# First full version of a hand-synchronised two-layer kernel: id-routed expert layer and top-2 MoE with a shared expert, using float32r hi/lo matmuls and a 56-step pipeline over five engines

A Trainium2 kernel in raw Bass, reviewed for correctness before it was run.

## The reference

~~~python
import numpy as np
import jax
import jax.numpy as jnp
def _softmax(x, axis=-1):
    return jax.nn.softmax(x, axis=axis)
def _gelu(x):
    return jax.nn.gelu(x, approximate=True)
def _silu(x):
    return jax.nn.silu(x)
def _sigmoid(x):
    return jax.nn.sigmoid(x)
def _layernorm(x, axis=-1, eps=1e-05):
    m = jnp.mean(x, axis=axis, keepdims=True)
    v = jnp.var(x, axis=axis, keepdims=True)
    return (x - m) / jnp.sqrt(v + eps)
def _scatter_add(tgt, idx, src, axis=0):
    return tgt.at[idx].add(src)
def _segment_sum(src, seg, n):
    return jax.ops.segment_sum(src, seg, n)
kernel_name = 'mk_xattn_ffn_d1_seqx_r8_2b48e6'
def setup_inputs(seed: int=0):
    np.random.seed(seed)
    _w = jnp.asarray
    def _rec_inputs():
        import jax
        import jax.numpy as jnp
        _rk = jax.random.key(seed)
        x = -0.000125 + 0.9999 * jax.random.normal(jax.random.fold_in(_rk, 1), (4, 256, 256), jnp.float32)
        _lenS = 256 - jax.random.randint(jax.random.fold_in(_rk, 7), (4,), 0, max(1, 256 // 4) + 1, jnp.int32)
        _lenS2 = 256 - jax.random.randint(jax.random.fold_in(_rk, 8), (4,), 0, max(1, 256 // 4) + 1, jnp.int32)
        itok_BxS_13_99985 = jax.random.randint(jax.random.fold_in(_rk, 11), (4, 256), 13, 99986, jnp.int32)
        _ctx_2048P = jax.random.normal(jax.random.fold_in(_rk, 12), (4, 16, 256), jnp.float32)
        _ctx_2048c = jax.random.dirichlet(jax.random.fold_in(_rk, 512), 0.3 * jnp.ones((16,), jnp.float32), (4, 256))
        _ctx_2048t = jnp.einsum('bsk,bkd->bsd', _ctx_2048c, _ctx_2048P)
        _ctx_2048t = _ctx_2048t * jax.lax.rsqrt(jnp.mean(jnp.square(_ctx_2048t)) + 1e-12) * 0.953939
        ctx_2048 = 6.82029e-06 + 0.0200006 * (_ctx_2048t + 0.3 * jax.random.normal(jax.random.fold_in(_rk, 612), (4, 256, 256), jnp.float32))
        return (x, itok_BxS_13_99985, ctx_2048)
    x, itok_BxS_13_99985, ctx_2048 = _rec_inputs()
    def _L0_xattn_setup():
        import jax, jax.numpy as jnp
        import numpy as np
        B, S, D = (4, 512, 256)
        E = 4
        F = 1024 // E
        VOCAB = 12500
        key = jax.random.key(seed)
        k1, k2, k3, k4, k5 = jax.random.split(key, 5)
        hidden_states = jax.random.normal(k1, (B, S, D), dtype=jnp.float32)
        token_ids = jax.random.randint(k2, (B, S), 0, VOCAB, dtype=jnp.int64)
        Wg = jax.random.normal(k3, (E, F, D), dtype=jnp.float32) * 0.02
        Wu = jax.random.normal(k4, (E, F, D), dtype=jnp.float32) * 0.02
        Wd = jax.random.normal(k5, (E, D, F), dtype=jnp.float32) * 0.02
        return {'hidden_states': hidden_states, 'token_ids': token_ids, 'Wg': Wg, 'Wu': Wu, 'Wd': Wd}
    _L0_xattn_all = _L0_xattn_setup()
    _L0_xattn_in = {k: v for k, v in _L0_xattn_all.items() if k in ()}
    del _L0_xattn_all
    def _L0_ffn_setup():
        import jax, jax.numpy as jnp
        import numpy as np
        B, T, C = (2, 128, 256)
        E, TOPK = (8, 2)
        F_MOE = 176
        F_SHARED = 704
        key = jax.random.key(seed)
        ks = jax.random.split(key, 9)
        s = 0.02
        return {'x': jax.random.normal(ks[0], (B, T, C), dtype=jnp.float32), 'gate_w': jax.random.normal(ks[1], (E, C), dtype=jnp.float32) * s, 'expert_fc1': jax.random.normal(ks[2], (E, F_MOE, C), dtype=jnp.float32) * s, 'expert_fc2': jax.random.normal(ks[3], (E, F_MOE, C), dtype=jnp.float32) * s, 'expert_proj': jax.random.normal(ks[4], (E, C, F_MOE), dtype=jnp.float32) * s, 'shared_fc1': jax.random.normal(ks[5], (F_SHARED, C), dtype=jnp.float32) * s, 'shared_fc2': jax.random.normal(ks[6], (F_SHARED, C), dtype=jnp.float32) * s, 'shared_proj': jax.random.normal(ks[7], (C, F_SHARED), dtype=jnp.float32) * s, 'shared_gate_w': jax.random.normal(ks[8], (1, C), dtype=jnp.float32) * s}
    _L0_ffn_all = _L0_ffn_setup()
    _L0_ffn_in = {k: v for k, v in _L0_ffn_all.items() if k in ('gate_w', 'expert_fc1', 'expert_fc2', 'expert_proj', 'shared_fc1', 'shared_fc2', 'shared_proj', 'shared_gate_w')}
    del _L0_ffn_all
    return {'x': x, 'itok_BxS_13_99985': itok_BxS_13_99985, 'ctx_2048': ctx_2048, 'L0_ffn_gate_w': _L0_ffn_in['gate_w'], 'L0_ffn_expert_fc1': _L0_ffn_in['expert_fc1'], 'L0_ffn_expert_fc2': _L0_ffn_in['expert_fc2'], 'L0_ffn_expert_proj': _L0_ffn_in['expert_proj'], 'L0_ffn_shared_fc1': _L0_ffn_in['shared_fc1'], 'L0_ffn_shared_fc2': _L0_ffn_in['shared_fc2'], 'L0_ffn_shared_proj': _L0_ffn_in['shared_proj'], 'L0_ffn_shared_gate_w': _L0_ffn_in['shared_gate_w']}
def reference(x, itok_BxS_13_99985, ctx_2048, L0_ffn_gate_w, L0_ffn_expert_fc1, L0_ffn_expert_fc2, L0_ffn_expert_proj, L0_ffn_shared_fc1, L0_ffn_shared_fc2, L0_ffn_shared_proj, L0_ffn_shared_gate_w):
    import jax
    import jax.numpy as jnp
    def _L0_xattn_ref(hidden_states, token_ids, Wg, Wu, Wd):
        import jax, jax.numpy as jnp
        import numpy as np
        B, S, D = (4, 512, 256)
        E = 4
        F = 1024 // E
        VOCAB = 12500
        tokens_per_expert = VOCAB // E
        tid = jnp.clip(token_ids, 0, VOCAB - 1)
        expert_ids = jnp.minimum(tid // tokens_per_expert, E - 1)
        out = jnp.zeros_like(hidden_states)
        for e in range(E):
            g = jax.nn.silu(jnp.einsum('bsd,fd->bsf', hidden_states, Wg[e]))
            u = jnp.einsum('bsd,fd->bsf', hidden_states, Wu[e])
            y = jnp.einsum('bsf,df->bsd', g * u, Wd[e])
            out = jnp.where((expert_ids == e)[..., None], y, out)
        return out
    def _L0_ffn_ref(x, gate_w, expert_fc1, expert_fc2, expert_proj, shared_fc1, shared_fc2, shared_proj, shared_gate_w):
        import jax, jax.numpy as jnp
        import numpy as np
        B, T, C = (2, 128, 256)
        E, TOPK = (8, 2)
        F_MOE = 176
        F_SHARED = 704
        b, t, c = x.shape
        xf = x.reshape(-1, c)
        n = xf.shape[0]
        router = xf @ gate_w.T
        probs = jax.nn.softmax(router.astype(jnp.float32), axis=1).astype(x.dtype)
        top_p, top_i = jax.lax.top_k(probs, TOPK)
        combine = jnp.zeros((n, E), dtype=x.dtype).at[jnp.arange(n)[:, None], top_i].set(top_p)
        h1 = jnp.einsum('nc,efc->enf', xf, expert_fc1)
        h2 = jnp.einsum('nc,efc->enf', xf, expert_fc2)
        h = jax.nn.silu(h1) * h2
        out_e = jnp.einsum('enf,ecf->enc', h, expert_proj)
        y = jnp.einsum('ne,enc->nc', combine, out_e)
        s1 = xf @ shared_fc1.T
        s2 = xf @ shared_fc2.T
        shared = jax.nn.silu(s1) * s2 @ shared_proj.T
        y = y + jax.nn.sigmoid(xf @ shared_gate_w.T) * shared
        return y.reshape(b, t, c)
    x = x + _L0_xattn_ref(_layernorm(x, axis=-1), itok_BxS_13_99985, ctx_2048, ctx_2048, ctx_2048)
    x = x + _L0_ffn_ref(_layernorm(x, axis=-1), L0_ffn_gate_w, L0_ffn_expert_fc1, L0_ffn_expert_fc2, L0_ffn_expert_proj, L0_ffn_shared_fc1, L0_ffn_shared_fc2, L0_ffn_shared_proj, L0_ffn_shared_gate_w)
    return x
_drawn_inputs = setup_inputs
def setup_inputs(seed=0):
    import zlib
    import numpy as np
    out = dict(_drawn_inputs(seed))
    spreads = {}
    factors = {'L0_ffn_gate_w': 8.0,
     'L0_ffn_expert_fc1': 8.0,
     'L0_ffn_expert_fc2': 8.0,
     'L0_ffn_expert_proj': 8.0,
     'L0_ffn_shared_fc1': 3.984,
     'L0_ffn_shared_fc2': 3.964,
     'L0_ffn_shared_proj': 3.954,
     'L0_ffn_shared_gate_w': 8.0}
    for name, (base, spread) in spreads.items():
        noise = np.random.default_rng([zlib.crc32(name.encode()), seed]).standard_normal(out[name].shape)
        drawn = base * np.exp(spread * noise) if base else spread * noise
        out[name] = jnp.asarray(drawn.astype(out[name].dtype))
    for name, factor in factors.items():
        out[name] = (out[name] * factor).astype(out[name].dtype)
    return out
~~~

## The kernel

A first version; none has passed the check yet.

The kernel runs both layers on one core in raw Bass. Tokens stay resident in `xs`, are normalised and transposed half by half, then pass through 50 feed-forward units whose up-projection, activation, split and down-projection are pipelined with `LAG = 2`. Each fp32 matmul that goes through `three` becomes three float32r matmuls on rounded high parts and residual low parts. Weights stream through a three-slot `stage` ring, and explicit semaphores link the sync, scalar, vector, gpsimd and tensor programs.

~~~python
from contextlib import ExitStack
import concourse.bass as bass
from concourse import mybir
ALU = mybir.AluOpType
ACT = mybir.ActivationFunctionType
AX = mybir.AxisListType
F32 = mybir.dt.float32
F32R = mybir.dt.float32r
BF16 = mybir.dt.bfloat16
I32 = mybir.dt.int32
U32 = mybir.dt.uint32
P = 128
D = 256
KD = D // P
TOK = 1024
NT = TOK // P
HALF = 512
TH = HALF // P
E1 = 4
F1 = 256
VOCAB = 12500
E2 = 8
F2 = 176
FS = 704
NJ1 = E1 * F1 // P
NJX = E2 * F2 // P
NJS = -(-FS // P)
NJ2 = NJX + NJS
WT = 3 * D
GW = 16
NG = 10
EPS = 1e-5
LAG = 2
NSTAGE = 3
def schedule():
    h1 = [("u1", 0, j) for j in range(NJ1)], [("u1", 1, j) for j in range(NJ1)]
    sh = [("us", 0, j) for j in range(NJS)], [("us", 1, j) for j in range(NJS)]
    ex = [("ux", 0, j) for j in range(NJX)], [("ux", 1, j) for j in range(NJX)]
    return ([("t", 0, 0), ("t", 0, 1)] + h1[0] + h1[1][:6] + [("t", 1, 0)] + h1[1][6:]
            + sh[0][:5] + [("t", 1, 1), ("r", 0, 0)] + sh[0][5:] + sh[1][:4] + [("c", 0, 0)] + sh[1][4:]
            + ex[0] + ex[1])
STEPS = schedule()
UNITS = [i for i, s in enumerate(STEPS) if s[0][0] == "u"]
T_STEPS = [i for i, s in enumerate(STEPS) if s[0] == "t"]
LAST_OF_GROUP = {"u1": NJ1 - 1, "us": NJS - 1, "ux": NJX - 1}
def downs_after(i):
    n = len(STEPS)
    if i < n - 1:
        return [u for u, s in enumerate(UNITS) if s + LAG == i]
    return [u for u, s in enumerate(UNITS) if s + LAG >= i]
def ends_group(u):
    kind, _, j = STEPS[UNITS[u]]
    return j == LAST_OF_GROUP[kind]
def group_of(u):
    return sum(ends_group(v) for v in range(u))
def first_of_group(u):
    return STEPS[UNITS[u]][2] == 0
def units_until(i):
    return sum(s < i for s in UNITS)
def t_index(i):
    return sum(s[0] == "t" for s in STEPS[:i])
def program(nc, x, ids, ctx_t, w2, gate, out):
    with ExitStack() as ctx:
        def sb(name, shape, dt):
            return ctx.enter_context(nc.sbuf_tensor(name, shape, dt))
        def sem(name):
            return ctx.enter_context(nc.semaphore(name))
        w1_hi = sb("w1_hi", [P, E1, KD, F1], F32R)
        w1_lo = sb("w1_lo", [P, E1, KD, F1], F32R)
        w2_hi = sb("w2_hi", [P, NJ2, WT], F32R)
        w2_lo = sb("w2_lo", [P, NJ2, WT], F32R)
        g_raw = sb("g_raw", [P, KD, NG], F32)
        g_hi = sb("g_hi", [P, KD, NG], F32R)
        g_lo = sb("g_lo", [P, KD, NG], F32R)
        stage = sb("stage", [P, NSTAGE, WT], F32)
        xs = sb("xs", [P, NT, D], F32)
        xn = sb("xn", [P, TH, D], F32)
        xt_hi = sb("xt_hi", [P, KD, TOK], F32R)
        xt_lo = sb("xt_lo", [P, KD, TOK], F32R)
        idb = sb("idb", [P, HALF], I32)
        eid = sb("eid", [P, HALF], BF16)
        mask = sb("mask", [P, E1, TOK], BF16)
        work = sb("work", [P, 6, HALF], F32)
        sg = work[:, 0:2]
        sm = work[:, 2:4]
        hf = work[:, 4:6]
        h_hi = sb("h_hi", [P, 3, HALF], F32R)
        h_lo = sb("h_lo", [P, 3, HALF], F32R)
        ident = sb("ident", [P, P], F32)
        iota8 = sb("iota8", [P, E2], F32)
        sel_f = work[0:E2].rearrange("e a b -> e (a b)")[:, 0:NJX * P]
        sel = sb("sel", [E2, NJX * P], F32R)
        half_neg = sb("half_neg", [P, TH], F32)
        st = sb("st", [P, NT, 6], F32)
        mv = sb("mv", [P, NT, 2], F32)
        ve = sb("ve", [P, NT], F32)
        rstd = sb("rstd", [P, NT], F32)
        nmr = sb("nmr", [P, NT], F32)
        mx = sb("mx", [P, NT], F32)
        lg = sb("lg", [P, NT, E2], F32)
        ee = sb("ee", [P, NT, E2], F32)
        eg = sb("eg", [P, NT], F32)
        gs = sb("gs", [P, NT], F32)
        es = sb("es", [P, NT], F32)
        m8 = sb("m8", [P, NT, 8], F32)
        i8 = sb("i8", [P, NT, 8], U32)
        i8f = sb("i8f", [P, NT, 8], F32)
        comb = sb("comb", [P, NT, E2], F32)
        ct_hi = sb("ct_hi", [E2, TOK], F32R)
        ct_lo = sb("ct_lo", [E2, TOK], F32R)
        slot = [[ctx.enter_context(nc.psum_tensor(f"slot{i}_{b}", [P, HALF], F32)) for b in range(3)]
                for i in range(2)]
        yb = [ctx.enter_context(nc.psum_tensor(f"y{b}", [P, 2, D], F32)) for b in range(TH // 2)]
        x_in = sem("x_in")
        g_in = sem("g_in")
        ids_in = [sem(f"ids_in{h}") for h in range(2)]
        stage_in = [sem(f"stage_in{i}") for i in range(NSTAGE)]
        consts = sem("consts")
        sel_ok = sem("sel_ok")
        stage_free = sem("stage_free")
        whi_ok = sem("whi_ok")
        ghi_ok = sem("ghi_ok")
        g_ok = sem("g_ok")
        ids_used = sem("ids_used")
        mask_ok = sem("mask_ok")
        ve_ok = sem("ve_ok")
        rstd_ok = sem("rstd_ok")
        nmr_ok = sem("nmr_ok")
        xn_ok = sem("xn_ok")
        z_ok = sem("z_ok")
        drained = sem("drained")
        thi_ok = sem("thi_ok")
        silu_ok = sem("silu_ok")
        sm_ok = sem("sm_ok")
        hhi_ok = sem("hhi_ok")
        hlo_ok = sem("hlo_ok")
        down_ok = sem("down_ok")
        y_free = sem("y_free")
        lg_ok = sem("lg_ok")
        exp_ok = sem("exp_ok")
        comb_ok = sem("comb_ok")
        cthi_ok = sem("cthi_ok")
        chain = sem("chain")
        out_ok = sem("out_ok")
        stored = sem("stored")
        xf = x.rearrange("(t p) d -> p t d", p=P)
        of = out.rearrange("(t p) d -> p t d", p=P)
        NC1 = E1
        W2_ORDER = [NJX + j for j in range(NJS)] + list(range(NJX))
        NSTG = NC1 + NJ2
        def w2_ready(kind, j):
            tile = NJX + j if kind == "us" else j
            return NC1 + W2_ORDER.index(tile) + 1
        def stage_views(n):
            if n < NC1:
                raw = stage[:, n % NSTAGE, 0:KD * F1].rearrange("p (k f) -> p k f", k=KD)
                return raw, w1_hi[:, n], w1_lo[:, n]
            j = W2_ORDER[n - NC1]
            return stage[:, n % NSTAGE, 0:WT], w2_hi[:, j], w2_lo[:, j]
        block = ctx.enter_context(nc.Block())
        @block.sync
        def _(sp):
            for h in range(2):
                sp.dma_start(xs[:, TH * h:TH * h + TH], xf[:, TH * h:TH * h + TH]).then_inc(x_in, 16)
            for n in range(NSTG):
                if n >= NSTAGE:
                    sp.wait_ge(stage_free, n - NSTAGE + 1)
                if n < NC1:
                    src, dst = ctx_t[:, n], stage_views(n)[0]
                else:
                    src, dst = w2[W2_ORDER[n - NC1]], stage[:, n % NSTAGE, 0:WT]
                sp.dma_start(dst, src).then_inc(stage_in[n % NSTAGE], 16)
                if n == 1:
                    sp.dma_start(idb[:], ids[0:HALF].partition_broadcast(P)).then_inc(ids_in[0], 16)
                    sp.dma_start(g_raw[:], gate).then_inc(g_in, 16)
                if n == NSTAGE:
                    sp.wait_ge(ids_used, 1)
                    sp.dma_start(idb[:], ids[HALF:TOK].partition_broadcast(P)).then_inc(ids_in[1], 16)
            for t in range(NT):
                sp.wait_ge(out_ok, t + 1)
                sp.dma_start(of[:, t], xs[:, t]).then_inc(stored, 16)
            sp.wait_ge(stored, 16 * NT)
        @block.gpsimd
        def _(pool):
            nc.gpsimd.memset(half_neg[:], -0.5)
            nc.gpsimd.memset(ident[:], 0.0)
            nc.gpsimd.memset(sel_f, 1.0)
            nc.gpsimd.iota(iota8[:], pattern=[[1, E2]], base=0, channel_multiplier=0,
                           allow_small_or_imprecise_dtypes=True).then_inc(consts, 1)
            pool.wait_ge(consts, 1)
            nc.gpsimd.affine_select(out=ident[:], in_=ident[:], compare_op=ALU.not_equal, fill=1.0,
                                    base=0, pattern=[[-1, P]], channel_multiplier=1).then_inc(consts, 1)
            nc.gpsimd.affine_select(out=sel_f, in_=sel_f, compare_op=ALU.is_ge, fill=0.0, base=0,
                                    pattern=[[1, NJX * P]], channel_multiplier=-F2).then_inc(sel_ok, 1)
            pool.wait_ge(sel_ok, 1)
            nc.gpsimd.affine_select(out=sel_f, in_=sel_f, compare_op=ALU.is_gt, fill=0.0, base=F2,
                                    pattern=[[-1, NJX * P]], channel_multiplier=F2).then_inc(sel_ok, 1)
            pool.wait_ge(sel_ok, 2)
            nc.gpsimd.tensor_copy(sel[:], sel_f).then_inc(sel_ok, 1)
            def rstds(n):
                t = TH * (n % 2)
                pool.wait_ge(ve_ok, n + 1)
                nc.gpsimd.tensor_tensor(rstd[:, t:t + TH], ve[:, t:t + TH], half_neg[:],
                                        ALU.pow).then_inc(rstd_ok, 1)
            def split_lo(n):
                raw, hi, lo = stage_views(n)
                pool.wait_ge(whi_ok, n + 1)
                nc.gpsimd.tensor_tensor(lo, raw, hi.bitcast(F32), ALU.subtract).then_inc(stage_free, 1)
            rstds(0)
            rstds(1)
            done = 0
            for _ in range(2):
                split_lo(done)
                done += 1
            n_norm = 2
            u = 0
            for i, (kind, h, j) in enumerate(STEPS):
                if kind == "u1":
                    pool.wait_ge(silu_ok, u + 1)
                    pool.wait_ge(mask_ok, h + 1)
                    if u >= 2:
                        pool.wait_ge(drained, UNITS[u - 2] + 1)
                    nc.gpsimd.tensor_tensor(sm[:, u % 2], sg[:, u % 2],
                                            mask[:, j * P // F1, h * HALF:(h + 1) * HALF],
                                            ALU.mult).then_inc(sm_ok, 1)
                    u += 1
                if done < NSTG and kind in ("u1", "us"):
                    split_lo(done)
                    done += 1
                if kind == "u1" and h == 1 and j == 2:
                    rstds(2)
                if kind == "us" and h == 0 and j == 1:
                    rstds(3)
        @block.scalar
        def _(act):
            def split_hi(n):
                raw, hi, _ = stage_views(n)
                act.wait_ge(stage_in[n % NSTAGE], 16 * (n // NSTAGE + 1))
                nc.scalar.copy(hi, raw).then_inc(whi_ok, 1)
            def normalize(n):
                act.wait_ge(nmr_ok, n + 1)
                if n:
                    act.wait_ge(z_ok, T_STEPS[n - 1] + 1)
                for t in range(TH):
                    g = TH * (n % 2) + t
                    nc.scalar.activation(xn[:, t], xs[:, g], ACT.Identity, bias=nmr[:, g:g + 1],
                                         scale=rstd[:, g:g + 1]).then_inc(xn_ok, 1)
            normalize(0)
            split_hi(0)
            done = 1
            u = 0
            pending = []
            def split_h(v):
                act.wait_ge(drained, UNITS[v] + 1)
                if v >= 3:
                    act.wait_ge(down_ok, v - 2)
                nc.scalar.copy(h_hi[:, v % 3], hf[:, v % 2]).then_inc(hhi_ok, 1)
            for i, (kind, h, j) in enumerate(STEPS):
                s = slot[i % 2]
                act.wait_ge(z_ok, i + 1)
                if kind == "t":
                    n = t_index(i)
                    cols = slice(h * HALF, (h + 1) * HALF)
                    for k in range(KD):
                        nc.scalar.copy(xt_hi[:, k, cols], s[k][:]).then_inc(thi_ok, 1)
                    if n == 0:
                        normalize(1)
                        split_hi(1)
                        done = 2
                elif kind == "r":
                    act.wait_ge(lg_ok, 1)
                    nc.scalar.activation(ee[:], lg[:], ACT.Exp).then_inc(exp_ok, 1)
                    nc.scalar.activation(eg[:], s[0][:, 0:NT * GW].rearrange("p (t g) -> p t g", g=GW)[:, :, E2],
                                         ACT.Exp, scale=-1.0).then_inc(exp_ok, 1)
                elif kind == "c":
                    for g in range(2):
                        nc.scalar.copy(ct_hi[:, g * HALF:(g + 1) * HALF], s[g][0:E2, :]).then_inc(cthi_ok, 1)
                else:
                    if u == 0:
                        act.wait_ge(sel_ok, 3)
                    if u >= 2:
                        act.wait_ge(drained, UNITS[u - 2] + 1)
                    nc.scalar.activation(sg[:, u % 2], s[0][:], ACT.Silu).then_inc(silu_ok, 1)
                    pending.append(u)
                    u += 1
                if len(pending) > 1 or (pending and kind in "trc"):
                    split_h(pending.pop(0))
                if done < NSTG and kind in ("u1", "us"):
                    split_hi(done)
                    done += 1
                if i == NORM_STEP[2]:
                    normalize(2)
                if i == NORM_STEP[3]:
                    normalize(3)
                if i == 1:
                    act.wait_ge(g_in, 16)
                    nc.scalar.copy(g_hi[:], g_raw[:]).then_inc(ghi_ok, 1)
            for v in pending:
                split_h(v)
        @block.vector
        def _(dve):
            links = [0]
            def link(ins):
                links[0] += 1
                ins.then_inc(chain, 1)
                dve.wait_ge(chain, links[0])
            def statistics(n):
                t0 = TH * (n % 2)
                if n < 2:
                    dve.wait_ge(x_in, 16 * (n + 1))
                for t in range(t0, t0 + TH):
                    last = nc.vector.bn_stats(st[:, t], xs[:, t])
                link(last)
                for t in range(t0, t0 + TH):
                    last = nc.vector.bn_aggr(mv[:, t], st[:, t])
                link(last)
                nc.vector.tensor_scalar(ve[:, t0:t0 + TH], mv[:, t0:t0 + TH, 1], EPS, None,
                                        ALU.add).then_inc(ve_ok, 1)
                dve.wait_ge(rstd_ok, n + 1)
                nc.vector.scalar_tensor_tensor(nmr[:, t0:t0 + TH], mv[:, t0:t0 + TH, 0], -1.0,
                                               rstd[:, t0:t0 + TH], ALU.mult, ALU.mult).then_inc(nmr_ok, 1)
            def masks(h):
                cols = slice(h * HALF, (h + 1) * HALF)
                dve.wait_ge(ids_in[h], 16)
                link(nc.vector.tensor_scalar(eid[:], idb[:], float(VOCAB // E1), None, ALU.is_ge))
                link(nc.vector.scalar_tensor_tensor(eid[:], idb[:], float(2 * (VOCAB // E1)), eid[:],
                                                    ALU.is_ge, ALU.add))
                nc.vector.scalar_tensor_tensor(eid[:], idb[:], float(3 * (VOCAB // E1)), eid[:],
                                               ALU.is_ge, ALU.add).then_inc(ids_used, 1)
                dve.wait_ge(ids_used, h + 1)
                for e in range(E1):
                    last = nc.vector.tensor_scalar(mask[:, e, cols], eid[:], float(e), None, ALU.is_equal)
                last.then_inc(mask_ok, 1)
                dve.wait_ge(mask_ok, h + 1)
            def split_h(v):
                dve.wait_ge(hhi_ok, v + 1)
                nc.vector.tensor_tensor(h_lo[:, v % 3], hf[:, v % 2], h_hi[:, v % 3].bitcast(F32),
                                        ALU.subtract).then_inc(hlo_ok, 1)
            def drain_y(g, h):
                dve.wait_ge(down_ok, GROUP_END[g] + 1)
                for t in range(TH):
                    n = h * TH + t
                    y = yb[t // 2][:, t % 2]
                    if g in (2, 3):
                        ins = nc.vector.scalar_tensor_tensor(xs[:, n], y, gs[:, n:n + 1], xs[:, n],
                                                             ALU.mult, ALU.add)
                    else:
                        ins = nc.vector.tensor_tensor(xs[:, n], y, xs[:, n], ALU.add)
                    if g >= 4:
                        ins.then_inc(out_ok, 1)
                if g < 4:
                    ins.then_inc(y_free, 1)
            statistics(0)
            statistics(1)
            masks(0)
            u = 0
            pending = []
            for i, (kind, h, j) in enumerate(STEPS):
                s = slot[i % 2]
                dve.wait_ge(z_ok, i + 1)
                if kind == "t":
                    n = t_index(i)
                    cols = slice(h * HALF, (h + 1) * HALF)
                    for k in range(KD):
                        dve.wait_ge(thi_ok, KD * n + k + 1)
                        last = nc.vector.tensor_tensor(xt_lo[:, k, cols], s[k][:],
                                                       xt_hi[:, k, cols].bitcast(F32), ALU.subtract)
                    last.then_inc(drained, 1)
                    if n == 1:
                        masks(1)
                        dve.wait_ge(ghi_ok, 1)
                        nc.vector.tensor_tensor(g_lo[:], g_raw[:], g_hi[:].bitcast(F32),
                                                ALU.subtract).then_inc(g_ok, 1)
                elif kind == "r":
                    logit = s[0][:, 0:NT * GW].rearrange("p (t g) -> p t g", g=GW)
                    link(nc.vector.tensor_reduce(mx[:], logit[:, :, 0:E2], AX.X, ALU.max))
                    nc.vector.tensor_tensor(lg[:], logit[:, :, 0:E2],
                                            mx[:].unsqueeze(2).broadcast_to([P, NT, E2]),
                                            ALU.subtract).then_inc(lg_ok, 1)
                    dve.wait_ge(exp_ok, 2)
                    nc.vector.tensor_scalar(gs[:], eg[:], 1.0, None, ALU.add).then_inc(drained, 1)
                    dve.wait_ge(drained, i + 1)
                    link(nc.vector.reciprocal(gs[:], gs[:]))
                    link(nc.vector.tensor_reduce(es[:], ee[:], AX.X, ALU.add))
                    link(nc.vector.reciprocal(es[:], es[:]))
                    for t in range(NT):
                        last = nc.vector.max(m8[:, t], ee[:, t])
                    link(last)
                    for t in range(NT):
                        last = nc.vector.max_index(i8[:, t], m8[:, t], ee[:, t])
                    link(last)
                    link(nc.vector.tensor_copy(i8f[:], i8[:]))
                    for t in range(NT):
                        last = nc.vector.tensor_scalar(comb[:, t], iota8[:], i8f[:, t, 0:1], None, ALU.is_equal)
                    link(last)
                    for t in range(NT):
                        last = nc.vector.scalar_tensor_tensor(comb[:, t], iota8[:], i8f[:, t, 1:2], comb[:, t],
                                                              ALU.is_equal, ALU.add)
                    link(last)
                    for t in range(NT):
                        last = nc.vector.scalar_tensor_tensor(comb[:, t], comb[:, t], es[:, t:t + 1], ee[:, t],
                                                              ALU.mult, ALU.mult)
                    last.then_inc(comb_ok, 1)
                elif kind == "c":
                    for g in range(2):
                        dve.wait_ge(cthi_ok, g + 1)
                        cols = slice(g * HALF, (g + 1) * HALF)
                        last = nc.vector.tensor_tensor(ct_lo[:, cols], s[g][0:E2, :],
                                                       ct_hi[:, cols].bitcast(F32), ALU.subtract)
                    last.then_inc(drained, 1)
                else:
                    dve.wait_ge(silu_ok, u + 1)
                    if kind == "u1":
                        dve.wait_ge(sm_ok, u + 1)
                        a, b = sm[:, u % 2], s[0]
                    elif kind == "us":
                        a, b = sg[:, u % 2], s[1]
                    else:
                        link(nc.vector.tensor_tensor(sm[:, u % 2], sg[:, u % 2], s[2][:], ALU.mult))
                        a, b = sm[:, u % 2], s[1]
                    nc.vector.tensor_tensor(hf[:, u % 2], a, b[:],
                                            ALU.mult).then_inc(drained, 1)
                    pending.append(u)
                    u += 1
                if len(pending) > 1 or (pending and kind in "trc"):
                    split_h(pending.pop(0))
                for g, end in enumerate(GROUP_END):
                    if i == UNITS[end] + LAG and i < len(STEPS) - 1:
                        drain_y(g, STEPS[UNITS[end]][1])
                        if g < 2:
                            dve.wait_ge(y_free, g + 1)
                        if g < 2:
                            statistics(2 + g)
            for v in pending:
                split_h(v)
            drain_y(len(GROUP_END) - 1, 1)
        @block.tensor
        def _(pe):
            def three(ps, lhs, rhs, start, stop):
                (lh, ll), (rh, rl) = lhs, rhs
                nc.tensor.matmul(ps, lh, rh, start=start, stop=False, skip_group_check=True)
                nc.tensor.matmul(ps, lh, rl, start=False, stop=False, skip_group_check=True)
                return nc.tensor.matmul(ps, ll, rh, start=False, stop=stop, skip_group_check=True)
            def down(u):
                kind, h, j = STEPS[UNITS[u]]
                pe.wait_ge(hlo_ok, u + 1)
                g = group_of(u)
                if first_of_group(u) and g == 5:
                    pe.wait_ge(out_ok, TH)
                elif first_of_group(u) and g:
                    pe.wait_ge(y_free, g)
                for t in range(TH):
                    cols = slice(t * P, t * P + P)
                    if kind == "u1":
                        w = [a[:, j * P // F1, j % KD, :] for a in (w1_hi, w1_lo)]
                    else:
                        tile = NJX + j if kind == "us" else j
                        w = [a[:, tile, 2 * D:3 * D] for a in (w2_hi, w2_lo)]
                    last = three(yb[t // 2][:, t % 2], [a[:, u % 3, cols] for a in (h_hi, h_lo)], w,
                                 first_of_group(u) and t % 2 == 0, ends_group(u))
                last.then_inc(down_ok, 1)
            pe.wait_ge(consts, 2)
            for i, (kind, h, j) in enumerate(STEPS):
                s = slot[i % 2]
                if i >= 2:
                    pe.wait_ge(drained, i - 1)
                cols = slice(h * HALF, (h + 1) * HALF)
                if kind == "t":
                    n = t_index(i)
                    pe.wait_ge(xn_ok, TH * (n + 1))
                    for k in range(KD):
                        for t in range(TH):
                            last = nc.tensor.transpose(s[k][:, t * P:t * P + P], xn[:, t, k * P:k * P + P],
                                                       ident[:])
                elif kind == "r":
                    pe.wait_ge(drained, T_STEPS[3] + 1)
                    pe.wait_ge(g_ok, 1)
                    for t in range(NT):
                        for k in range(KD):
                            last = three(s[0][:, t * GW:t * GW + NG],
                                         [a[:, k, t * P:t * P + P] for a in (xt_hi, xt_lo)],
                                         [a[:, k, :] for a in (g_hi, g_lo)], k == 0, k == KD - 1)
                elif kind == "c":
                    pe.wait_ge(comb_ok, 1)
                    for t in range(NT):
                        last = nc.tensor.transpose(s[t // TH][0:E2, (t % TH) * P:(t % TH) * P + P],
                                                   comb[:, t], ident[:])
                else:
                    if kind == "u1":
                        pe.wait_ge(drained, T_STEPS[h] + 1)
                        pe.wait_ge(stage_free, j * P // F1 + 1)
                        tiles = [(0, [[a[:, j * P // F1, k, (j % 2) * P:(j % 2) * P + P] for a in (w1_hi, w1_lo)]
                                      for k in range(KD)])]
                    else:
                        pe.wait_ge(drained, T_STEPS[2 + h] + 1)
                        pe.wait_ge(stage_free, w2_ready(kind, j))
                        tile = NJX + j if kind == "us" else j
                        tiles = [(b, [[a[:, tile, b * D + k * P:b * D + k * P + P] for a in (w2_hi, w2_lo)]
                                      for k in range(KD)]) for b in range(2)]
                    for b, w in tiles:
                        for k in range(KD):
                            last = three(s[b][:], w[k], [a[:, k, cols] for a in (xt_hi, xt_lo)],
                                         k == 0, k == KD - 1)
                    if kind == "ux":
                        pe.wait_ge(sel_ok, 3)
                        pe.wait_ge(drained, STEPS.index(("c", 0, 0)) + 1)
                        nc.tensor.matmul(s[2][:], sel[:, j * P:j * P + P], ct_hi[:, cols], start=True, stop=False)
                        last = nc.tensor.matmul(s[2][:], sel[:, j * P:j * P + P], ct_lo[:, cols],
                                                start=False, stop=True)
                last.then_inc(z_ok, 1)
                for u in downs_after(i):
                    down(u)
GROUP_END = [u for u in range(len(UNITS)) if ends_group(u)]
NORM_STEP = {2: UNITS[GROUP_END[0]] + LAG + 1, 3: UNITS[GROUP_END[1]] + LAG + 1}
def kernel(**inputs):
    import numpy as np
    import concourse.bacc as bacc
    from concourse import mybir as mb
    from concourse.bass_utils import run_bass_kernel_spmd
    x = np.ascontiguousarray(inputs["x"]).reshape(TOK, D)
    ids = np.ascontiguousarray(inputs["itok_BxS_13_99985"]).reshape(TOK)
    ctx_t = np.ascontiguousarray(np.asarray(inputs["ctx_2048"]).reshape(E1, F1, KD, P).transpose(3, 0, 2, 1))
    def join(expert, shared):
        a = np.zeros((NJ2 * P, D), np.float32)
        a[:E2 * F2] = np.asarray(expert).reshape(E2 * F2, D)
        a[NJX * P:NJX * P + FS] = np.asarray(shared)
        return a
    fc1 = join(inputs["L0_ffn_expert_fc1"], inputs["L0_ffn_shared_fc1"])
    fc2 = join(inputs["L0_ffn_expert_fc2"], inputs["L0_ffn_shared_fc2"])
    proj = join(np.asarray(inputs["L0_ffn_expert_proj"]).transpose(0, 2, 1),
                np.asarray(inputs["L0_ffn_shared_proj"]).T)
    w2 = np.zeros((NJ2, P, WT), np.float32)
    for b, fc in enumerate((fc1, fc2)):
        w2[:, :, b * D:(b + 1) * D] = fc.reshape(NJ2, P, KD, P).transpose(0, 3, 2, 1).reshape(NJ2, P, D)
    w2[:, :, 2 * D:] = proj.reshape(NJ2, P, D)
    gate = np.zeros((P, KD, NG), np.float32)
    gate[:, :, :E2] = np.asarray(inputs["L0_ffn_gate_w"]).reshape(E2, KD, P).transpose(2, 1, 0)
    gate[:, :, E2] = np.asarray(inputs["L0_ffn_shared_gate_w"]).reshape(KD, P).T
    nc = bacc.Bacc("TRN2", target_bir_lowering=False, num_devices=1)
    arrays = {"x_in_dram": x, "ids_dram": ids, "ctx_t_dram": ctx_t, "w2_dram": w2, "gate_dram": gate}
    args = [nc.dram_tensor(k, a.shape, mb.dt.from_np(a.dtype), kind="ExternalInput").ap() for k, a in arrays.items()]
    out = nc.dram_tensor("out_dram", (TOK, D), mb.dt.float32, kind="ExternalOutput").ap()
    program(nc, *args, out)
    r = run_bass_kernel_spmd(nc, [arrays], core_ids=[0])
    return r.results[0]["out_dram"].reshape(inputs["x"].shape)
~~~

## The check

The check is the build for the chip, then a run in the instruction-level simulator with its race detector on. The run must end, and the outputs must be finite and agree with the reference within bounds. The ways it can end:

A. it passes
B. a data race: two accesses to the same memory (SBUF, PSUM or DRAM) that nothing orders, a PSUM bank conflict among them
C. a semaphore race: a wait that different increments can meet, or an increment or clear that is not ordered with a wait and can change what the wait sees
D. deadlock or hang: instructions wait on each other for ever, whether the build finds the cycle, the simulator stops, or the run times out
E. NaN or inf turns up in an output or on the way
F. wrong values: finite, but they differ from the reference by more than the check allows
G. a read of memory that was never written or still holds another tile's data, or an access out of bounds
H. the build refuses the kernel: no space, an operand or instruction that the hardware rules do not allow, or a check of the builder such as low-precision accumulation
I. the chip stops the program with an error

## The review, before the run

**Space.** The SBUF tensors add up to about 211,200 bytes per partition, against roughly 212,992 usable. That is tight but fits, helped by `sel_f` borrowing `work`. PSUM takes six slot banks plus two `yb` banks, which is all eight.

**Schedule.** There are 56 steps and 50 units. `GROUP_END` is [7, 15, 21, 27, 38, 49] and `NORM_STEP` is {2: 12, 3: 21}.

**Deadlock, the tightest places.**
- At step 11 the vector engine drains group 0, then waits for `rstd_ok` 3. Pool supplies it at step 12, after `silu_ok` 11 and `whi_ok` 13. Those need only `drained` 11 or 12, already given, and scalar runs `split_hi(12)` before `normalize(2)`.
- Step 20 is the same shape: Pool needs `whi_ok` 20, which scalar gives at step 20.
- Group starts wait `y_free` 1 to 4, then `out_ok` 4. Each is raised one step earlier.
- `split_h(49)` waits `down_ok` 47, which step 54 provides. No cycle found.

**PSUM slots.** PE waits `drained >= i - 1`, so step i-2 has been emptied. Vector's drain follows `silu_ok`, `thi_ok`, `exp_ok` or `cthi_ok`, so scalar's reads are covered too. Scalar and vector never share a bank at once; in a transpose step vector reads `s[0]` while scalar reads `s[1]`.

**Accumulation.** In `yb`, only `t % 2 == 0` starts. The other half of the bank finds clear bits and overwrites. Router groups each finish before the next start clears the bank's bits.

**Rings.**
- `sg` and `sm` wait `drained` of u-2.
- `h_hi` waits `down_ok, v - 2`.
- `hf` is protected because vector waited for `hhi_ok` of u-2.
- `xn` waits for the previous transpose.
- `stage` reuse waits `stage_free`, and each slot has its own DMA semaphore.

**Same-engine dependencies.** Vector read-after-write pairs go through `link`, `drained`, `ids_used` or `y_free`. Pool waits `consts` and `sel_ok` between its in-place selects.

**Layouts and numerics.** `ctx_t` serves both projections, because its transposed reading gives `Wd`. Thresholds 3125, 6250 and 9375 match the clipped division. 8 × 176 = 1408 fills 11 tiles exactly, and shared padding is zero. `NG = 10` keeps the moving width even. The three-term split keeps near-fp32 accuracy.

**Least trusted: `x_in`.** Sync issues two loads back to back on one semaphore:

`sp.dma_start(xs[:, TH * h:TH * h + TH], ...).then_inc(x_in, 16)`

Nothing separates the two trips of that loop. Vector then runs `dve.wait_ge(x_in, 16 * (n + 1))`, which is 16 for `statistics(0)` and 32 for `statistics(1)`. Both transfers are in flight, so `x_in` can reach 32. The value 16 can come from the first load, from the second, or from a mixture of per-engine increments.

The Trainium skill's "DMA: Bandwidth & Descriptors" states that completion is not FIFO per issuing engine, and that two in-flight DMAs sharing a semaphore can satisfy the earlier wait too soon. So the wait for 16 does not prove that `xs[:, 0:4]` has landed before `bn_stats` reads it. The wait for 32 is sound.

No other DMA semaphore has this problem. `stage_in` is per slot with gated reuse, `ids_in` is per half, `g_in` has one transfer, and `stored` is awaited only at its total. All compute semaphores have one in-order producer. A detector that treats one queue as FIFO would let `x_in` through; otherwise this wait is ambiguous. One semaphore per half would close it.

**Remaining doubts.** Builder acceptance of Pool `pow` and of float32r outputs on Pool is unconfirmed. The same `x_in` fault could also be reported as a plain data race on `xs`.

Chances: A 26%, B 8%, C 51%, D 2%, E 1%, F 3%, G 1%, H 7%, I 1%.

Forecast: C.

## The result

The version failed with a semaphore race.

~~~text
SemaphoreRace: DVE (I-628) waits for semaphore $100 x_in >= 16, which can be met by SP (I-52) (incremented it to 16) and also by SP (I-53) (incremented it to 32): on hardware the wait may pass after either.
~~~

## The repair

A later version passed the same check. Against the failing version:

~~~diff
--- before.py
+++ after.py
@@ -36,8 +36,8 @@
     h1 = [("u1", 0, j) for j in range(NJ1)], [("u1", 1, j) for j in range(NJ1)]
     sh = [("us", 0, j) for j in range(NJS)], [("us", 1, j) for j in range(NJS)]
     ex = [("ux", 0, j) for j in range(NJX)], [("ux", 1, j) for j in range(NJX)]
-    return ([("t", 0, 0), ("t", 0, 1)] + h1[0] + h1[1][:6] + [("t", 1, 0)] + h1[1][6:]
-            + sh[0][:5] + [("t", 1, 1), ("r", 0, 0)] + sh[0][5:] + sh[1][:4] + [("c", 0, 0)] + sh[1][4:]
+    return ([("t", 0, 0), ("t", 1, 0)] + h1[0] + h1[1][:6] + [("t", 0, 0)] + h1[1][6:]
+            + sh[0][:5] + [("t", 1, 0), ("r", 0, 0)] + sh[0][5:] + sh[1][:4] + [("c", 0, 0)] + sh[1][4:]
             + ex[0] + ex[1])
 STEPS = schedule()
 UNITS = [i for i, s in enumerate(STEPS) if s[0][0] == "u"]
@@ -111,7 +111,7 @@
         slot = [[ctx.enter_context(nc.psum_tensor(f"slot{i}_{b}", [P, HALF], F32)) for b in range(3)]
                 for i in range(2)]
         yb = [ctx.enter_context(nc.psum_tensor(f"y{b}", [P, 2, D], F32)) for b in range(TH // 2)]
-        x_in = sem("x_in")
+        x_in = [sem(f"x_in{h}") for h in range(2)]
         g_in = sem("g_in")
         ids_in = [sem(f"ids_in{h}") for h in range(2)]
         stage_in = [sem(f"stage_in{i}") for i in range(NSTAGE)]
@@ -161,7 +161,7 @@
         @block.sync
         def _(sp):
             for h in range(2):
-                sp.dma_start(xs[:, TH * h:TH * h + TH], xf[:, TH * h:TH * h + TH]).then_inc(x_in, 16)
+                sp.dma_start(xs[:, TH * h:TH * h + TH], xf[:, TH * h:TH * h + TH]).then_inc(x_in[h], 16)
             for n in range(NSTG):
                 if n >= NSTAGE:
                     sp.wait_ge(stage_free, n - NSTAGE + 1)
@@ -307,7 +307,7 @@
             def statistics(n):
                 t0 = TH * (n % 2)
                 if n < 2:
-                    dve.wait_ge(x_in, 16 * (n + 1))
+                    dve.wait_ge(x_in[n], 16)
                 for t in range(t0, t0 + TH):
                     last = nc.vector.bn_stats(st[:, t], xs[:, t])
                 link(last)
@@ -418,6 +418,8 @@
                     else:
                         link(nc.vector.tensor_tensor(sm[:, u % 2], sg[:, u % 2], s[2][:], ALU.mult))
                         a, b = sm[:, u % 2], s[1]
+                    if u >= 2:
+                        dve.wait_ge(hlo_ok, u - 1)
                     nc.vector.tensor_tensor(hf[:, u % 2], a, b[:],
                                             ALU.mult).then_inc(drained, 1)
                     pending.append(u)
~~~

## Which parts matter

Each of these was run through the same check:

- only the part of the repair at lines 39 to 40 (from `return ([("t", 0, 0), ("t", 0, 1)] + h1[0] + h1[1][:6] + [("t", 1, 0)]`) of the failing version: failed with a semaphore race, as before
- only the part of the repair at lines 421 to 421 (from `nc.vector.tensor_tensor(hf[:, u % 2], a, b[:],`) of the failing version: failed with a semaphore race, as before
- the repair without its part at lines 39 to 40 (from `return ([("t", 0, 0), ("t", 0, 1)] + h1[0] + h1[1][:6] + [("t", 1, 0)]`) of the failing version: failed with a data race ("RaceCondition: Single-core race (core 0) / WRITE(xt_hi) without proper synchronization with prior op READ(xt_hi) which is PE instruction #19, but this WRITE is only synchronized with PE instructions through #16. / Prior Instruction I-1207 :  PE Matmult out=[dt.float32@slot0_0_set:[[512, 128], [1, 512]]] in=[dt.float32r@xt_hi_set:[[2048, 128], [1, 512]], dt.float32r@w1_lo_set:[[2048, 128], [1, 128]]] start_tensor_calc=False stop_tensor_calc=False tile_size=(128, 128) tile_position=(0, 0) ")
- the repair without its part at lines 421 to 421 (from `nc.vector.tensor_tensor(hf[:, u % 2], a, b[:],`) of the failing version: failed with a data race ("RaceCondition: Single-core race (core 0) / WRITE(work) without proper synchronization with prior op READ(work) which is DVE instruction #42, but this WRITE is only synchronized with DVE instructions through #40. / Prior Instruction I-700 : DVE TensorTensor wait:S[hhi_ok]>=1 out=[dt.float32r@h_lo_set:[[1536, 128], [1, 512]]] in=[dt.float32@work_set+2048:[[3072, 128], [1, 512]], dt.float32@h_hi_set:[[1536, 128], [1, 512]]] op=AluOpType.subtract  update:S[hlo_ok]++1")

## Why

**The fault.** Sync loads `xs` in two transfers that signal one semaphore, with nothing between them:

`sp.dma_start(xs[:, TH * h:TH * h + TH], xf[:, TH * h:TH * h + TH]).then_inc(x_in, 16)`

The tool's I-52 and I-53 are these two trips. They are the only increments of `x_in`, and the message gives their totals as 16 and 32.

The waiter is `dve.wait_ge(x_in, 16 * (n + 1))`. Only `statistics(0)` asks for 16. That 16 is meant to say that `xs[:, 0:4]` has landed. But both transfers can be in flight, and the tool counts either as able to meet the wait; on a chip, 16 can be a mixture of per-engine increments from both. The wait then passes without proving that `bn_stats` may read the first half. The wait for 32 in `statistics(1)` is sound, because it needs both transfers.

**The cure.** The repair declares `x_in` as two semaphores, increments `x_in[h]`, and waits with `dve.wait_ge(x_in[n], 16)`. Each value now has one producer, so this is a real ordering and not a silenced check. The runs that kept only the `schedule()` part or only the `hlo_ok` part both failed with the semaphore race as before. The two runs that kept the `x_in` change no longer reported it.

**The other two parts.** They have nothing to do with the semaphore race. Each removes a separate data race that the first failure hid, and leaving either out still fails.

*`schedule()`.* Steps unpack as `(kind, h, j)`. The old `("t", 0, 0), ("t", 0, 1)` gives h = 0 both times, and the later pair gives h = 1 both times. `normalize(n)` takes tokens by `n % 2`, that is 0, 1, 0, 1, while the transposed columns follow `h`. So step 1 wrote the second half's tokens into columns 0 to 511.

Unit 0, at step 2, reads those columns after `pe.wait_ge(drained, T_STEPS[h] + 1)`, which is 1 and covers step 0 only. Steps 0 and 1 issue 8 transposes each, making PE instructions 1 to 16. The first `three` of step 2 is 17 to 19, and number 19 multiplies `w1_lo` by `xt_hi` into slot 0, as the tool prints. The scalar copy of step 1 waits `z_ok` 2, so it is ordered only through number 16.

The repaired tuples send each half to its own columns. The old ones would also have mixed up tokens, and from step 10 read columns 512 to 1023 that were not written until step 16 (not run).

*`hlo_ok`.* `split_h(v)` on vector reads `hf[:, v % 2]`, and unit v + 2 overwrites it on the same engine. Counting vector instructions:

- two `statistics` make 20
- `masks(0)` makes 27
- the `xt_lo` writes of steps 0 and 1, `masks(1)` and `g_lo` reach 39
- unit 0's write of `hf` is 40, and unit 1's is 41
- `split_h(0)` is 42, and unit 2's write is 43

The semaphores order 43 only through 40, by way of the other engines' waits on `drained`. The added `dve.wait_ge(hlo_ok, u - 1)` waits for `split_h(u - 2)`, which is earlier in program order.

**Not settled.** The `x_in` change alone was not run, nor the other two parts together without it. Which of the two data races would be reported first after it is not shown.

## On a chip

The `x_in` race can do harm on a chip: the Trainium skill's "DMA: Bandwidth & Descriptors" says completion is not FIFO per issuing engine, and reports stale words on trn2 when two in-flight DMAs shared a semaphore. Here `bn_stats` could read first-half tokens that have not landed, and give wrong statistics without an error. No chip run of this kernel is shown.

## The review in hindsight

The forecast was right, and the deciding step was to ask whether both `x_in` loads can be in flight when vector waits for 16, and then to separate the unsound wait for 16 from the sound wait for 32.

One closure around it was false, and one check was missing. "`hf` is protected because vector waited for `hhi_ok` of u-2" covers scalar's read only. Vector itself reads `hf` again in `split_h`, after that very wait, and no semaphore ordered this read before unit u's write. The same-engine paragraph listed read-after-write pairs and never looked at a read followed by an overwrite.

The rings list leaves out `xt_hi` and `xt_lo` altogether. Setting `cols = slice(h * HALF, (h + 1) * HALF)` beside `g = TH * (n % 2) + t` for n = 0 to 3 would have shown halves 0, 0, 1, 1 against 0, 1, 0, 1. The transposes then visibly land in the wrong columns. Either fault would have failed the check once `x_in` was mended.

## What to carry to other kernels

When several DMAs are issued without a wait between them, give each its own semaphore, or wait only for the total. Without such a wait, an intermediate multiple of 16 on a shared semaphore does not say which transfer landed.

In a hand-synchronised ring, list every reader of a buffer, those on the writer's own engine included, and name the semaphore that orders each before the overwrite; the race detector asked for one between two vector instructions.

Where a schedule is a list of tuples, tabulate the unpacked fields against the other index that selects the data. A first failure can hide further ones, so keep checking after the reported one is found.
